# A change to a kernel

A Trainium2 kernel in raw Bass. Each change is traced through the code before it is run; then its result is given, and at the end why.

## The inputs

The reference program's inputs, by name, type and shape:

~~~text
L0_attn_x: float32 [8, 512, 256]
L0_attn_w_qkv: float32 [256, 768]
L0_attn_b_qkv: float32 [768]
L0_attn_w_out: float32 [256, 256]
L0_attn_b_out: float32 [256]
L0_ffn_wqkv: float32 [2, 256, 1536]
L0_ffn_q_scale: float32 [2, 64]
L0_ffn_k_scale: float32 [2, 64]
L0_ffn_wo: float32 [2, 512, 256]
L0_ffn_ln_g: float32 [2, 256]
L0_ffn_ln_b: float32 [2, 256]
L0_ffn_w1: float32 [2, 256, 1364]
L0_ffn_b1: float32 [2, 1364]
L0_ffn_w2: float32 [2, 682, 256]
L0_ffn_b2: float32 [2, 256]
~~~

## The kernel

This version passes the check below. Parts that the changes do not touch are left out, as marked.

~~~python
from contextlib import ExitStack
from dataclasses import dataclass
import numpy as np
import concourse.bass as bass
from concourse import mybir
F32 = mybir.dt.float32
F32R = mybir.dt.float32r
BF16 = mybir.dt.bfloat16
ALU = mybir.AluOpType
ACT = mybir.ActivationFunctionType
AX = mybir.AxisListType
P = 128
NEG = -1.0e30
MADE = 15
LN_EPS = 1e-5
NB, S, DM = 8, 512, 256
TB = S // P
KT = DM // P
AH, AD = 16, 16
HP = 4
AG = AH // HP
FH, FD = 8, 64
INNER = FH * FD
HID = 682
DEPTH = 2
def wait_apart(eng, K, sem, value):
    if not isinstance(value, int):
        value = eng.snap(eng.to_reg(value))
        eng.wait_ge(K["made"], MADE)
    eng.wait_ge(sem, value)
def constants(nc, ctx):
    sb = lambda name, shape, dt: ctx.enter_context(nc.sbuf_tensor(name, shape, dt))
    return {
# ... lines 34 to 39 left out
        "made": ctx.enter_context(nc.semaphore("const_made")),
    }
def make_constants(pool, k):
    made = k["made"]
    pool.memset(k["ident"][:, :], 0.0).then_inc(made, 1)
    pool.wait_ge(made, 1)
    pool.affine_select(out=k["ident"][:, :], in_=k["ident"][:, :], compare_op=ALU.not_equal, fill=1.0, base=0,
                       pattern=[[-1, P]], channel_multiplier=1).then_inc(made, 1)
    pool.memset(k["identb"][:, :], 0.0).then_inc(made, 1)
    pool.memset(k["window"][:, :, :], 0.0).then_inc(made, 1)
    pool.memset(k["window_sw"][:, :, :], 0.0).then_inc(made, 1)
    pool.wait_ge(made, 5)
    pool.affine_select(out=k["identb"][:, :], in_=k["identb"][:, :], compare_op=ALU.not_equal, fill=1.0, base=0,
                       pattern=[[-1, P]], channel_multiplier=1).then_inc(made, 1)
    for m, n, sign in ((k["window"], 1, -1), (k["window"], 0, 1)):
        pool.affine_select(out=m[:, n, :], in_=m[:, n, :], compare_op=ALU.is_ge, fill=NEG, base=0,
                           pattern=[[sign, P]], channel_multiplier=-sign).then_inc(made, 1)
    for at in (0, P // 2):
        pool.wait_ge(made, 8 + 4 * at // P)
        m = k["window_sw"][at:at + P // 2]
        pool.affine_select(out=m[:, 0, :], in_=m[:, 0, :], compare_op=ALU.is_ge, fill=NEG, base=at - P // 2,
                           pattern=[[1, P]], channel_multiplier=-1).then_inc(made, 1)
        pool.affine_select(out=m[:, 1, :], in_=m[:, 1, :], compare_op=ALU.is_ge, fill=NEG, base=P // 2 - at,
                           pattern=[[-1, P]], channel_multiplier=1).then_inc(made, 1)
    pool.wait_ge(made, 12)
    pool.memset(k["half"][:, :], -0.5).then_inc(made, 1)
    pool.memset(k["least"][:, 0:1], -1e-24).then_inc(made, 1)
    pool.memset(k["least"][:, 1:2], 1e-24).then_inc(made, 1)
    pool.wait_ge(made, MADE)
class Stage:
    def __init__(self, steps, ahead, opening, base, **engines):
        self.steps, self.ahead, self.opening, self.base, self.engines = steps, ahead, opening, base, engines
# ... lines 72 to 107 left out
PLACES = [
    dict(w=0, work=32768, xt=69632, Q=77888, K=98368, V=114752, rots=122944, xr=127040, negm=131136, mrow=135232,
         PT=140352, PS=156736, rr=162880, pick=166976, zt=172096, zh=180288, zl=188480, wo=196672),
    dict(w=131136, work=163968, xt=155712, Q=100416, K=0, V=16384, rots=200832, xr=94976, negm=40960, mrow=45056,
         PT=50688, PS=67072, rr=73216, pick=93696, zt=77312, zh=85504, zl=32768, wo=122944)]
class ZeroRows:
    def __init__(self, nc, ctx, rows):
        self.rows, self.tile = rows, ctx.enter_context(nc.sbuf_tensor("zero_row", [NB, DM // 4], F32))
        self.made, self.out = ctx.enter_context(nc.semaphore("zero_set")), ctx.enter_context(nc.semaphore("zero_out"))
    def set(self, dve):
        dve.memset(self.tile[:, :], 0.0).then_inc(self.made, 1)
    def store(self, sp):
        sp.wait_ge(self.made, 1)
# ... lines 121 to 125 left out
def first_attention(nc, ctx, K, at, banks, scr, w, xin, rows_out, zeros, ahead, x, w_qkv, b_qkv, w_out, b_out, dst):
    sb = lambda name, shape, dt=F32: ctx.enter_context(nc.sbuf_tensor("a_" + name, shape, dt))
    put = lambda offset, name, shape, dt=F32: at(offset, "a_" + name, shape, dt)
    sem = lambda name: ctx.enter_context(nc.semaphore("a_" + name))
# ... lines 130 to 134 left out
    part_f = put(65536, "part_f", [P, 2, S])
    qk_hi, qk_lo = put(49152, "qk_hi", [P, 4, S], F32R), put(57344, "qk_lo", [P, 4, S], F32R)
    ODD, SHIFT = 64, 63
    Q, Kk = put(77888, "Q", [P, AH // 2, S + P], F32R), put(98368, "K", [P, AH // 2, S], F32R)
    tri = put(205888, "tri", [P, 2, P], BF16)
    V = put(114752, "V", [P, TB, AH, 32])
    negm = sb("negm", [P, TB, AH])
# ... lines 142 to 148 stand in the diff
    NC = S // 32
    ot, on = put(196672, "ot", [P, NC, 32]), put(198720, "on", [P, NC, 32], F32R)
    zn, rc = put(200768, "zn", [P, NC, AD]), sb("rc", [P, NC])
    ztf = put(201792, "ztf", [P, S])
    zt = put(172096, "zt", [P, AG, S], F32R)
    xr = put(188480, "xr", [P, TB, DM])
    y, out = put(192576, "y", [P, TB, DM]), rows_out
    st, mv = sb("st", [P, TB, 6]), sb("mv", [P, TB, 2])
    ve, rs, nb, half = sb("ve", [P, TB]), sb("rs", [P, TB]), sb("nb", [P, TB]), K["half"]
    FB = banks.single[0:2]
# ... lines 159 to 163 left out
    MX = banks.double
    SC = banks.single[2:4]
# ... lines 166 to 168 left out
    x_in, front_full, front_free = sem("x_in"), sem("front_full"), sem("front_free")
    lo_done, v_done, xhi_done, xlo_done = sem("lo_done"), sem("v_done"), sem("xhi_done"), sem("xlo_done")
    parts_out = [sem(f"parts_out{n}") for n in range(2)]
# ... lines 172 to 181 left out
    out_done, stored = sem("out_done"), ahead.ready
    NF, NE = 10, 4
# ... lines 184 to 186 left out
    STEPS = parse("""
# ... lines 188 to 195 left out
    FIRST = [s for s in STEPS if s[0][0] == "f"]
    def sync(sp):
# ... lines 198 to 208 left out
        def do(name, i, b):
            if name == "f_x":
                if not isinstance(b, int):
                    sp.wait_ge(front_full, (b - 1) * NF + 2)
                    sp.dma_start(xin[:, :, :], x[b].rearrange("(t p) d -> p t d", p=P)).then_inc(x_in, 16)
            elif name == "f_qe":
                sp.wait_ge(front_free, b * NE + 1 + i)
                sp.dma_start(scr[b, 0, P * i:P * i + P], qk_hi[:, i, :].bitcast(F32)).then_inc(parts_out[i // 2], 16)
                sp.wait_ge(lo_done, b * 4 + 1 + i)
                sp.dma_start(scr[b, 1, P * i:P * i + P], qk_lo[:, i, :].bitcast(F32)).then_inc(parts_out[i // 2], 16)
            elif name == "f_load":
                wait_apart(sp, K, parts_out[i // 2], b * 64 + 64)
# ... lines 221 to 226 left out
                for t, dst_t, order in ((t0, Q, (0, 0, 1)), (t0 + 1, Kk, (0, 1, 0))):
                    for slot, part in enumerate(order):
# ... lines 229 to 232 left out
                                .then_inc(stacked[i], 16)
            elif name in ("mt", "f_mt"):
                sp.wait_ge(mrow_done, b * AG + i + 1)
                for hh in range(2):
                    at = ODD * hh + SHIFT
                    for p in range(PG):
# ... lines 239 to 247 stand in the diff
                sp.wait_ge(front_full, NB * NF)
                sp.wait_ge(stored, 16)
                ahead.first(sp)
            elif name == "nwo":
                sp.wait_ge(o_full, NB * AG)
                ahead.load_wo(sp)
            elif name == "end" and isinstance(b, int):
                sp.wait_ge(out_done, NB * TB)
                sp.dma_start(dst[NB - 1, 1:1 + S].rearrange("(t p) d -> p t d", p=P), out[:, :, :])\
                    .then_inc(ahead.last, 16)
                zeros.done(sp)
        return do
    def gpsimd(pool):
# ... lines 261 to 265 left out
        for n, at in enumerate((0, ODD)):
# ... lines 267 to 270 left out
        for n, at in enumerate((32, ODD + 32)):
            pool.memset(Kk[at:at + 32, :, :].bitcast(F32), 1.0).then_inc(stacks_set, 1)
            pool.wait_ge(stacks_set, n + 1)
        def do(name, i, b):
            if name == "xr":
                pool.wait_ge(y_done, b * TB)
                pool.dma_start(xr[:, :, :], x[b].rearrange("(t p) d -> p t d", p=P)).then_inc(xr_in, 16)
            elif name == "f_qe":
                pool.wait_ge(front_free, b * NE + 1 + i)
                pool.wait_ge(parts_out[i // 2], b * 64)
                pool.tensor_tensor(qk_lo[:, i, :], part_f[:, i % 2, :], qk_hi[:, i, :], ALU.subtract)\
                    .then_inc(lo_done, 1)
            elif name in ("ms", "f_ms"):
# ... lines 284 to 289 left out
            elif name == "z1" and i < AG - 1:
                wait_apart(pool, K, norm, b * 8 + 2 * i + 2)
                pool.tensor_copy(on[:, :, 0:AD], zn[:, :, :]).then_inc(zn_split, 1)
                pool.wait_ge(zn_split, b * 8 + 2 * i + 1)
                pool.tensor_tensor(on[:, :, AD:2 * AD], zn[:, :, :], on[:, :, 0:AD], ALU.subtract)\
# ... lines 295 to 303 left out
            elif name == "end" and not isinstance(b, int):
# ... lines 305 to 307 left out
        return do
    def scalar(act):
        nc.scalar.preload_act_table_set("natural_log_exp_and_others")
        def do(name, i, b):
            if name == "f_xe":
                for h in range(KT):
                    act.wait_ge(front_full, b * NF + h + 1)
# ... lines 315 to 320 stand in the diff
                    act.wait_ge(b_loaded, 64)
            elif name == "f_qe":
                act.wait_ge(front_full, b * NF + 3 + i)
                act.wait_ge(parts_out[i // 2], b * 64)
                nc.scalar.activation(qk_hi[:, i, :], QK_IN[i][:, :], ACT.Identity,
                                     bias=bqk[:, i:i + 1])
                act.wait_ge(lo_done, b * 4 + max(i - 1, 0))
# ... lines 328 to 332 left out
            elif name == "z3":
# ... lines 334 to 337 left out
            elif name == "end":
# ... lines 339 to 343 left out
            elif name in ("mt", "f_mt"):
# ... lines 345 to 347 left out
            elif name in ("st", "f_st"):
# ... lines 349 to 356 left out
            elif name == "ns":
                act.wait_ge(front_full, NB * NF)
                ahead.high(act, ahead_raw, i)
        return do
    def vector(dve):
# ... lines 362 to 366 left out
        def do(name, i, b):
# ... lines 368 to 389 left out
            elif name == "f_v":
                dve.wait_ge(b_loaded, 64)
                dve.wait_ge(v_set, 2)
                dve.wait_ge(front_full, b * NF + 7 + i)
# ... lines 394 to 408 left out
            elif name == "z1":
# ... lines 410 to 414 left out
                if i == AG - 1:
                    dve.wait_ge(norm, b * 8 + 2 * i + 2)
                    dve.tensor_copy(on[:, :, 0:AD], zn[:, :, :]).then_inc(zn_split, 1)
# ... lines 418 to 425 left out
            elif name == "out":
# ... lines 427 to 433 left out
                dve.bn_stats(st[:, i, :], y[:, i, :]).then_inc(stats, 1)
# ... lines 435 to 442 left out
    def tensor(pe):
# ... lines 444 to 450 left out
        def do(name, i, b):
            if name == "f_x":
                pe.wait_ge(x_in, b * 16 + 16)
                for h in range(KT):
# ... lines 455 to 459 left out
                    if isinstance(b, int):
                        pe.wait_ge(K["made"], 2)
# ... lines 462 to 464 left out
                    m.then_inc(front_full, 1)
            elif name == "f_qk":
# ... lines 467 to 481 left out
                m.then_inc(front_full, 1)
            elif name == "f_v":
# ... lines 484 to 500 left out
                m.then_inc(front_full, 1)
            elif name in ("sm", "f_sm"):
# ... lines 503 to 509 left out
                if i == 0:
                    pe.wait_ge(tri_set, 4)
                    pe.wait_ge(K["made"], MADE)
# ... lines 513 to 596 left out
                for g in range(AG):
                    pe.matmul(Y_IN[i][:, 0:DM], zt[:, g, tok], wo_hi[:, g, :],
                              start=(g == 0), stop=False)
                    m = pe.matmul(Y_IN[i][:, 0:DM], zt[:, g, tok], wo_lo[:, g, :],
                                  start=False, stop=(g == AG - 1))
                m.then_inc(y_full, 1)
        return do
# ... lines 604 to 610 stand in the diff
        self.nc, self.x, self.wqkv, self.wo_w, self.w = nc, x, wqkv, wo_w, w
        self.w_hi, self.w_lo = (t[:, :].rearrange("p (k n) -> p k n", k=KT) for t in w)
        self.wo_hi, self.wo_lo = (at(place["wo"] + 4096 * n, f"lw{lay}_wo{n}", [P, INNER // P, DM], F32R)
                                  for n in range(2))
        self.wo = at(place["rr"], f"lw{lay}_wo_raw", [P, INNER // P, DM], F32)
        self.xin = xin
        self.x_in, self.loaded, self.hi_done, self.lo_done = sem("x_in"), sem("loaded"), sem("hi_done"), sem("lo_done")
# ... lines 618 to 633 left out
    def low(self, dve, raw, n):
        dve.wait_ge(self.hi_done, n + 1)
        if n < KT:
            dve.tensor_tensor(self.w_lo[:, n, :], raw[n], self.w_hi[:, n, :], ALU.subtract).then_inc(self.lo_done, 1)
        else:
            dve.tensor_tensor(self.wo_lo[:, :, :], self.wo[:, :, :], self.wo_hi[:, :, :], ALU.subtract)\
                .then_inc(self.lo_done, 1)
def local_attention(nc, ctx, K, at, place, banks, sem, lay, before, own, ahead, rows_out, x, q_scale, k_scale, rot, dst):
    sb = lambda name, shape, dt=F32: ctx.enter_context(nc.sbuf_tensor(f"l{lay}_" + name, shape, dt))
    put = lambda spot, name, shape, dt=F32, off=0: at(place[spot] + off, f"l{lay}_" + name, shape, dt)
    w_hi, w_lo, wo_hi, wo_lo, xin, x_in = own.w_hi, own.w_lo, own.wo_hi, own.wo_lo, own.xin, own.x_in
# ... lines 645 to 656 left out
    pick = put("pick", "pick", [P, 2, P], F32R)
    V = put("V", "V", [P, TB, INNER])
    ones = put("pick", "ones", [P, FD], off=1024)
# ... lines 660 to 662 left out
    zt = put("zt", "zt", [P, INNER // P, S])
    zh, zl = put("zh", "zh", [P, INNER // P, S], F32R), put("zl", "zl", [P, INNER // P, S], F32R)
    xr, out = put("xr", "xr", [P, TB, DM]), rows_out
    FB = [banks.double[0][:, n, :] for n in range(2)]
    MX = [banks.double[1][:, n, :] for n in range(2)]
    SC = banks.single[0:2]
    OB, SB = banks.single[2:4]
    YB = [OB, SB]
    base, end = lay * NB, lay * NB + NB
# ... lines 672 to 674 left out
    front_full, hi_done = sem("front_full"), sem("hi_done")
# ... lines 676 to 685 left out
    xr_in, stored = sem("xr_in"), ahead.ready
    NF, QK_AT, T_AT, V_AT = 22, 2, 10, 18
    FREED = V_AT
    PAIRS, UNITS = FH // 2, FH // 2 * TB // 2
    STEPS = parse("""
        f_x:0 f_xe:0 st:0 sm:4 f_qk:0 f_qe:0 st:1 f_qk:1 ps:0 f_qe:1 f_iv:0 f_qk:2 sm:5 f_qe:2 st:2 f_qk:3
        f_qe:3 sm:6 pv:0 f_qk:4 f_iv:1 f_qe:4 f_qk:5 f_qe:5 sm:7 sv:0 z:0 st:3 f_qk:6 ps:1 f_iv:2 f_qe:6 zn:0
        mt:1 f_qk:7 f_qe:7 st:4 f_iv:3 pv:1 st:5 ps:2 sv:1 z:1 st:6 zn:1 f_t:0 f_te:0 zs:0 pv:2 sv:2 f_sm:0
        f_t:1 zs:1 z:2 f_te:1 st:7 zn:2 f_sm:1 f_t:2 pv:3 f_te:2 f_sm:2 ps:3 f_t:3 sv:3 f_te:3 f_sm:3 xr:0 zs:2
        z:3 f_v:0 zn:3 zs:3 f_v:1 f_v:2 f_mt:0 f_v:3 out:0""")
# ... lines 696 to 702 stand in the diff
                    sp.wait_ge(signal, count)
                for w in range(2):
                    for c in range(2):
                        sp.dma_start(rots[:, w, c, :, :], rot[w, c].rearrange("(t p) d -> p t d", p=P))\
                            .then_inc(rots_in, 16)
            elif name == "f_x":
                if not isinstance(b, int):
                    sp.wait_ge(front_full, (b - 1) * NF + 2)
                    sp.wait_ge(own.ready, 16 * NB - 16)
                    sp.wait_ge(own.last, 16)
                    sp.dma_start(xin[:, :, :], x[b - base].rearrange("(t p) d -> p t d", p=P)).then_inc(x_in, 16)
            elif name == "xr":
                sp.wait_ge(y_done, b * TB)
                sp.wait_ge(own.ready, 16 * NB - 16)
                sp.wait_ge(own.last, 16)
                sp.dma_start(xr[:, :, :], x[b - base].rearrange("(t p) d -> p t d", p=P)).then_inc(xr_in, 16)
            elif name == "nw":
                sp.wait_ge(front_full, end * NF)
                ahead.load(sp)
            elif name == "nx":
                sp.wait_ge(stored, 16)
                ahead.load_h(sp, 0)
            elif name == "out" and isinstance(b, int):
                sp.wait_ge(y_done, end * TB)
                sp.dma_start(dst[NB - 1, 1:1 + S].rearrange("(t p) d -> p t d", p=P), out[:, :, :])\
                    .then_inc(ahead.last, 16)
        return do
# ... lines 730 to 735 stand in the diff
                pool.wait_ge(*before.tables)
                pool.memset(ones[:, :], 1.0).then_inc(pick_zero, 1)
                pool.memset(pick[:, :, :].bitcast(F32), 0.0).then_inc(pick_zero, 1)
                pool.wait_ge(pick_zero, 2 * lay + 2)
                for hh in range(2):
                    for pp in range(2):
                        r = FD * hh + LOW * pp
                        pool.memset(pick[r:r + 1, pp, :].bitcast(F32), 1.0).then_inc(pick_set, 1)
                pool.wait_ge(pick_set, 4 * lay + 4)
            elif name == "f_qe":
# ... lines 746 to 749 left out
            elif name == "f_iv":
# ... lines 751 to 758 left out
            elif name == "ps":
# ... lines 760 to 763 left out
            elif name == "zs":
# ... lines 765 to 770 left out
            elif name == "nz":
                pool.wait_ge(front_full, end * NF)
                ahead.zero(pool)
            elif name == "nm":
                ahead.mix(pool)
        return do
    def scalar(act):
# ... lines 778 to 785 stand in the diff
                        .then_inc(hi_done, 1)
            elif name == "f_qe":
                w = i % 2
                act.wait_ge(front_full, b * NF + QK_AT + i + 1)
                if not (isinstance(b, int) and i < 2):
                    act.wait_ge(ss_raw, b * 8 + i - 1)
                nc.scalar.activation(sq[:, w, :], FB[w][:, :], ACT.Square).then_inc(sq_done, 1)
            elif name == "f_iv":
# ... lines 794 to 804 left out
            elif name == "f_v":
                if isinstance(b, int) and i == 0:
                    act.wait_ge(*before.values)
                act.wait_ge(front_full, b * NF + V_AT + i + 1)
                nc.scalar.activation(V[:, i, :], FB[i % 2][:, :], ACT.Identity).then_inc(v_done, 1)
            elif name == "f_te":
                if isinstance(b, int) and i == 0:
                    act.wait_ge(*before.queries)
                for w, dst_t in enumerate((QH, KH)):
                    act.wait_ge(front_full, b * NF + T_AT + 2 * i + w + 1)
                    nc.scalar.activation(dst_t[:, i, 0:S], FB[w][:, :], ACT.Identity).then_inc(hi_done, 1)
            elif name in ("mt", "f_mt"):
                act.wait_ge(mt_full, b * 2 + i + 1)
                nc.scalar.activation(mrow[:, i, 0:S], SB[:, :], ACT.Identity).then_inc(mrow_done, 1)
            elif name == "st":
# ... lines 820 to 841 left out
    def vector(dve):
# ... lines 843 to 855 left out
        def do(name, i, b):
            if name == "rot":
                rotary_factors()
            elif name == "set":
                dve.wait_ge(*before.queries)
                dve.wait_ge(*before.values)
# ... lines 862 to 911 left out
            elif name == "out":
                dve.wait_ge(xr_in, b * 16 + 16)
                dve.wait_ge(own.ready, 16 * NB - 16)
                dve.wait_ge(own.last, 16)
# ... lines 916 to 923 left out
    def tensor(pe):
# ... lines 925 to 935 left out
        def do(name, i, b):
            if name == "banks":
                pe.wait_ge(*before.scores)
            elif name == "f_x":
                pe.wait_ge(x_in, (b - base) * 16 + 16)
                if isinstance(b, int):
                    pe.wait_ge(*before.front)
                for h in range(KT):
# ... lines 944 to 948 left out
                    m.then_inc(front_full, 1)
            elif name == "f_qk":
                w, tok = i % 2, slice(P * (i // 2), P * (i // 2) + P)
                pe.wait_ge(own.lo_done, KT)
# ... lines 953 to 961 left out
                m.then_inc(front_full, 1)
            elif name == "f_t":
                pe.wait_ge(rotated, b * 8 + 8)
                for w in range(2):
# ... lines 966 to 969 left out
                    m.then_inc(front_full, 1)
            elif name == "f_v":
# ... lines 972 to 979 left out
                m.then_inc(front_full, 1)
            elif name in ("sm", "f_sm"):
# ... lines 982 to 984 left out
                if name == "f_sm" and i == 0 and isinstance(b, int):
                    pe.wait_ge(*before.maxima)
# ... lines 987 to 996 left out
            elif name in ("mt", "f_mt"):
# ... lines 998 to 1001 left out
                elif name == "f_mt":
                    pe.wait_ge(*before.sums)
# ... lines 1004 to 1063 left out
            elif name == "out":
                pe.wait_ge(zl_done, b * PAIRS + PAIRS)
                pe.wait_ge(own.lo_done, KT + 1)
# ... lines 1067 to 1075 left out
    left = Left(front=(v_done, end * TB), maxima=(max_done, 2 * end * UNITS), scores=(exp_done, 2 * end * UNITS),
                sums=(y_done, end * TB), queries=(sc_full, 2 * end * UNITS))
    return Stage(STEPS, FIRST, FIRST, base, sync=sync, gpsimd=gpsimd, scalar=scalar, vector=vector, tensor=tensor), left
class FeedForwardWeights:
    def __init__(self, nc, ctx, lay, at, place, w, h, x, ln_g, ln_b, w1_w, b1_w, w2_w, b2_w):
        sem = lambda name: ctx.enter_context(nc.semaphore(f"mw{lay}_" + name))
        sb = lambda name, shape: ctx.enter_context(nc.sbuf_tensor(f"mw{lay}_" + name, shape, F32))
        self.nc, self.h, self.x = nc, h, x
        self.ln_g, self.ln_b, self.w1_w, self.b1_w, self.w2_w, self.b2_w = ln_g, ln_b, w1_w, b1_w, w2_w, b2_w
        self.NF = HID // P
# ... lines 1086 to 1089 left out
        put = lambda spot, off, name, shape, dt=F32: at(place[spot] + off, f"mw{lay}_" + name, shape, dt)
# ... lines 1091 to 1095 left out
        self.w2 = put("work", 11776, "w2", [P, NT, DM])
# ... lines 1097 to 1100 left out
        self.mix_set, self.hi_done, self.lo_done = sem("mix_set"), sem("hi_done"), sem("lo_done")
# ... lines 1102 to 1106 left out
    def load(self, sp):
        NF, NT, TAIL, AT, b1 = self.NF, self.NT, self.TAIL, self.AT, self.b1
# ... lines 1109 to 1115 left out
        for at in (0, AT):
            sp.dma_start(self.w2[at:at + TAIL, NF, :], self.w2_w[full:HID]).then_inc(self.w2_loaded, 16)
        sp.dma_start(self.w2[TAIL:TAIL + 1, NF, :], self.b2_w.unsqueeze(0)).then_inc(self.w2_loaded, 16)
# ... lines 1119 to 1125 left out
    def zero(self, pool):
        pool.memset(self.w2[:, self.NF, :], 0.0).then_inc(self.w2_zero, 1)
        pool.memset(self.mix_raw[:, :, :], 0.0).then_inc(self.mix_zero, 1)
    def mix(self, pool):
        NF, TAIL, AT, MIX = self.NF, self.TAIL, self.AT, self.MIX
# ... lines 1131 to 1134 left out
    def high(self, act, n):
# ... lines 1136 to 1139 left out
        else:
# ... lines 1141 to 1146 left out
            copy(self.w2_hi[:, 0:NF, :], self.w2[:, 0:NF, :], ACT.Copy).then_inc(self.hi_done, 1)
            copy(self.w2_hi[0:MIX, NF, :], self.w2[0:MIX, NF, :], ACT.Copy).then_inc(self.hi_done, 1)
    def low(self, dve, n):
        gam = self.gam
        if n < KT:
            dve.wait_ge(self.hi_done, n + 1)
            dve.scalar_tensor_tensor(out=self.w_lo[:, n, :], in0=self.w_raw[:, n, :], scalar=gam[:, n:n + 1],
                                     in1=self.w_hi[:, n, :], op0=ALU.mult, op1=ALU.subtract).then_inc(self.lo_done, 1)
        else:
            for k in range(KT):
                dve.wait_ge(self.hi_done, KT + k + 1)
                dve.scalar_tensor_tensor(out=self.mix_lo[:, k, :], in0=self.mix_raw[:, k, :], scalar=gam[:, k:k + 1],
                                         in1=self.mix_hi[:, k, :], op0=ALU.mult, op1=ALU.subtract)\
                    .then_inc(self.lo_done, 1)
            dve.wait_ge(self.hi_done, 2 * KT + 2)
            NF, MIX = self.NF, self.MIX
            dve.tensor_tensor(self.w2_lo[:, 0:NF, :], self.w2[:, 0:NF, :], self.w2_hi[:, 0:NF, :], ALU.subtract)\
                .then_inc(self.lo_done, 1)
            dve.tensor_tensor(self.w2_lo[0:MIX, NF, :], self.w2[0:MIX, NF, :], self.w2_hi[0:MIX, NF, :], ALU.subtract)\
                .then_inc(self.lo_done, 1)
def feed_forward(nc, ctx, K, at, place, raw_at, banks, sem, lay, before, own, ahead, rows_out, x, residual, dst):
    sb = lambda name, shape, dt=F32: ctx.enter_context(nc.sbuf_tensor(f"m{lay}_" + name, shape, dt))
    put = lambda spot, off, name, shape, dt=F32: at(place[spot] + off, f"m{lay}_" + name, shape, dt)
    last = residual is not None
    base, end = lay * NB, lay * NB + NB
    NF, TAIL, AT, MIX, NT = own.NF, own.TAIL, own.AT, own.MIX, own.NT
    w_raw, mix_raw, b1, bet, h, h_in = own.w_raw, own.mix_raw, own.b1, own.bet, own.h, own.h_in
    w_hi, w_lo, mix_hi, mix_lo, w2_hi, w2_lo = own.w_hi, own.w_lo, own.mix_hi, own.mix_lo, own.w2_hi, own.w2_lo
    if ahead is not None:
        ahead_raw = at(raw_at, f"m{lay}_ahead_raw", [P, KT, 3 * INNER], F32)
    hn = put("work", 32256, "hn", [P, TB, DM])
    st, mv = sb("st", [P, TB, 6]), sb("mv", [P, TB, 2])
# ... lines 1179 to 1183 left out
    xr = put("work", 4096, "xr", [P, TB, DM])
# ... lines 1185 to 1189 left out
    AB = [[banks.double[1][:, n, :] for n in range(2)], banks.single[0:2]]
    WB = [b[:, :].rearrange("p (t d) -> p t d", t=2) for b in banks.single[2:4]]
# ... lines 1192 to 1194 left out
    normed, turned, hi_done, lo_done = sem("normed"), sem("turned"), sem("hi_done"), sem("lo_done")
    w1_done, gate_done, hid_done = sem("w1_done"), sem("gate_done"), sem("hid_done")
    upper_done, lower_done, tail_done = sem("upper_done"), sem("lower_done"), sem("tail_done")
    w2_done, y_done, xr_in, res_in, stored = (
        sem("w2_done"), sem("y_done"), sem("xr_in"), sem("res_in") if last else None,
        sem("stored") if last else ahead.ready)
    last_stored = sem("last_stored") if last else ahead.last
# ... lines 1202 to 1205 left out
    STEPS = parse("""
        f_n:0 w1:2 h:2 f_m:0 w2:0 w1:3 w2:1 w1:4 h:3 h:4 f_in:0 xr:0 f_t:0 w1:5 w2:2 h:5 w2:3 w2:4 f_te:0 w2:5
        y:0 f_w1:0 f_h:0 f_w1:1 fin:0 f_h:1""")
    FIRST = [s for s in STEPS if s[0] in ("f_n", "f_m", "f_in", "f_t", "f_te", "f_w1", "f_h")]
    def sync(sp):
        def do(name, i, b):
            if name == "f_in":
                sp.wait_ge(normed, b * TB)
                sp.wait_ge(own.ready, 16 * NB - 16)
                sp.wait_ge(own.last, 16)
                own.load_h(sp, b - base)
            elif name == "banks":
                sp.wait_ge(own.lo_done, 2 * KT + 2)
                sp.wait_ge(bias_full, lay + 1)
            elif name == "xr":
                sp.wait_ge(y_done, b * TB)
                sp.wait_ge(own.ready, 16 * NB - 16)
                sp.wait_ge(own.last, 16)
                sp.dma_start(xr[:, :, :], x[b - base, 1:1 + S].rearrange("(t p) d -> p t d", p=P))\
                    .then_inc(xr_in, 16)
                if last:
# ... lines 1227 to 1232 stand in the diff
                sp.wait_ge(stored, 16)
                ahead.first(sp)
            elif name == "nwo":
                sp.wait_ge(w2_done, end * NT)
                ahead.load_wo(sp)
            elif name == "fin" and isinstance(b, int):
                if last:
                    sp.wait_ge(out_done, NB * TB)
                else:
                    sp.wait_ge(y_done, end * TB)
                sp.dma_start(dst[NB - 1].rearrange("(t p) d -> p t d", p=P), out[:, :, :])\
# ... lines 1244 to 1247 left out
    def gpsimd(pool):
        def do(name, i, b):
            if name == "set":
                pool.wait_ge(*before.queries)
                pool.memset(hid_hi[:, NF, :].bitcast(F32), 1.0).then_inc(ones_set, 1)
            elif name == "f_n":
# ... lines 1254 to 1260 left out
            elif name in ("h", "f_h") and i < NF:
# ... lines 1262 to 1264 left out
            elif name == "xr" and last:
                pool.wait_ge(xr_in, b * 16 + 16)
                pool.wait_ge(res_in, (b - base) * 16 + 16)
                pool.tensor_tensor(xr[:, :, :], xr[:, :, :], res[:, :, :], ALU.add).then_inc(res_done, 1)
# ... lines 1269 to 1280 left out
            elif name == "fin" and last:
                pool.wait_ge(stored, 16 * NB - 16)
        return do
    def scalar(act):
        def do(name, i, b):
# ... lines 1286 to 1310 left out
            elif name in ("h", "f_h"):
                rows = P if i < NF else TAIL
                act.wait_ge(hid_done, b * NT + i + 1)
                if name == "f_h" and isinstance(b, int) and i == 0:
                    act.wait_ge(*before.queries)
                if not isinstance(b, int) or b > 0:
                    act.wait_ge(w2_done, b * NT + (i + 1 - NT if name == "f_h" else 0))
# ... lines 1318 to 1324 left out
    def vector(dve):
        def do(name, i, b):
            if name == "w":
                dve.wait_ge(bias_full, lay + 1)
                dve.wait_ge(own.loaded, 80)
# ... lines 1330 to 1336 left out
            elif name == "f_n":
# ... lines 1338 to 1340 left out
                for t in range(TB):
                    dve.bn_stats(st[:, t, :], h[:, t, :]).then_inc(stats, 1)
# ... lines 1343 to 1346 left out
            elif name == "f_te":
                for k in range(KT):
                    dve.wait_ge(hi_done, b * KT + k + 1)
                    dve.tensor_tensor(ht_lo[:, k, :], FB[k][:, :], ht_hi[:, k, :], ALU.subtract)\
                        .then_inc(lo_done, 1)
# ... lines 1352 to 1368 left out
            elif name == "y":
                if not last:
                    dve.wait_ge(xr_in, b * 16 + 16)
                    dve.wait_ge(own.ready, 16 * NB - 16)
                    dve.wait_ge(own.last, 16)
# ... lines 1374 to 1389 left out
            elif name == "fin" and last:
                dve.wait_ge(rstd2_done, 2 * (b - base) + 2)
                dve.wait_ge(own.ready, 16 * NB - 16)
                dve.wait_ge(own.last, 16)
# ... lines 1394 to 1397 left out
            elif name == "ns":
                ahead.low(dve, [ahead_raw[:, k, :] for k in range(KT)], i)
        return do
    def tensor(pe):
# ... lines 1402 to 1405 left out
        def do(name, i, b):
            if name == "banks":
                pe.wait_ge(*before.sums)
            elif name == "w":
                pe.wait_ge(*before.maxima)
                pe.wait_ge(own.mix_set, 2)
                pe.wait_ge(own.loaded, 80)
# ... lines 1413 to 1422 left out
            elif name == "f_t":
                pe.wait_ge(normed, b * TB + TB)
                if isinstance(b, int):
                    pe.wait_ge(*before.front)
                for k in range(KT):
                    if not isinstance(b, int):
                        pe.wait_ge(lo_done, b * KT + k - 1)
                    for t in range(TB):
                        m = pe.transpose(FB[k][:, P * t:P * t + P], hn[:, t, P * k:P * k + P],
                                         K["ident"][:, :])
                    m.then_inc(turned, 1)
            elif name in ("w1", "f_w1"):
                if i == 0:
                    pe.wait_ge(own.lo_done, 2 * KT)
                    pe.wait_ge(lo_done, b * KT + 1)
                if name == "f_w1" and isinstance(b, int):
                    if i == 0:
                        pe.wait_ge(bias_done, 2 * lay + 2)
                    else:
                        pe.wait_ge(*before.scores)
                pe.wait_ge(hid_done, b * NT + max(i - 1, 0))
                if i < NF:
                    for f in range(KT):
                        if i == 0 and f == KT - 1:
                            pe.wait_ge(lo_done, b * KT + KT)
# ... lines 1448 to 1456 left out
            elif name == "w2":
                if i == 0:
                    pe.wait_ge(own.lo_done, 2 * KT + 2)
# ... lines 1460 to 1482 left out
    left = Left(front=(lo_done, end * KT), maxima=(hid_done, end * NT - 1), scores=(hid_done, end * NT),
                sums=(y_done, end * TB), queries=(w1_done, end * NT), values=(w1_done, end * NT),
                tables=(w2_done, end * NT))
    return Stage(STEPS, FIRST, (), base, sync=sync, gpsimd=gpsimd, scalar=scalar, vector=vector, tensor=tensor), left
def rotary():
# ... lines 1488 to 1491 left out
    freqs = np.concatenate([freqs, freqs], -1)
    base = (half + np.float32(0.4 * FD)) / np.float32(1.4 * FD)
    power = (t - np.float32(S // 2)) / np.float32(P // 2)
    scale = base[None, :].astype(np.float64) ** power[:, None].astype(np.float64)
    scale = np.concatenate([scale, scale], -1)
    cos, sin = np.cos(freqs.astype(np.float64)), np.sin(freqs.astype(np.float64))
# ... lines 1498 to 1533 stand in the diff
         "L0_ffn_q_scale", "L0_ffn_k_scale", "L0_ffn_wo", "L0_ffn_ln_g", "L0_ffn_ln_b", "L0_ffn_w1", "L0_ffn_b1",
         "L0_ffn_w2", "L0_ffn_b2", "rot"]
def program(nc, t, out):
    dram = lambda name, shape: nc.dram_tensor(name, shape, F32, kind="Internal").ap()
    scr = dram("qk_parts", [NB, 2, 4 * P, S])
    after_first = dram("after_first", [NB, S + 1, DM])
    after_attn = [dram(f"after_attn{i}", [NB, S + 1, DM]) for i in range(DEPTH)]
    after_layer = dram("after_layer", [NB, S + 1, DM])
    with ExitStack() as ctx:
        K = constants(nc, ctx)
        zeros = ZeroRows(nc, ctx, after_attn)
        banks = Banks(nc, ctx)
        start = -(-nc.sbuf_base // 32) * 32
        ctx.enter_context(nc.sbuf_tensor("room", [P, ROOM // 4], F32))
        at = lambda offset, name, shape, dt: nc.alloc_sbuf_tensor_at(name, shape, dt, offset=start + offset)
        xin, rows_out = at(24576, "xin", [P, TB, DM], F32), at(28672, "rows_out", [P, TB, DM], F32)
        w = [[at(PLACES[i]["w"] + 12288 * n, f"w{i}{n}", [P, KT * 3 * INNER], F32R) for n in range(2)]
# ... lines 1551 to 1557 left out
        stage, left = first_attention(nc, ctx, K, at, banks, scr, w[0], xin, rows_out, zeros, local[0], t["L0_attn_x"],
# ... lines 1559 to 1561 left out
        for i in range(DEPTH):
            stage, left = local_attention(nc, ctx, K, at, PLACES[i], banks, shared(nc, ctx, "l_", local_sems), i, left,
                                          local[i], feed[i], rows_out, inputs[i][:, 1:], t["L0_ffn_q_scale"][i],
                                          t["L0_ffn_k_scale"][i], t["rot"], after_attn[i])
            stages.append(stage)
            last = i == DEPTH - 1
            stage, left = feed_forward(nc, ctx, K, at, PLACES[i], None if last else PLACES[i + 1]["work"] + 16384, banks,
                                       shared(nc, ctx, "m_", feed_sems), i, left, feed[i],
# ... lines 1570 to 1597 left out
~~~

## The check

Each version is built for the chip and then run in the instruction-level simulator with its race detector on. The run must end, and the outputs must be finite and agree with the reference within bounds. A version can fail by a data race, a semaphore race, a deadlock, NaN or inf, wrong values, a read of memory that it has not written, or a refusal by the build. The simulator fills memory that was never written with NaN and refuses most reads of bytes that still belong to an earlier tile. The race detector takes semaphore waits and drains, with what follows from them, as order. Queue order serves between TensorE's matmuls and transposes, except in the row-tile case below; on another engine it does not order a compute instruction's write after an earlier compute instruction's read, whatever the distance. It also counts as data races, when nothing orders them, two engines on one PSUM bank and 32-partition quadrant, reads included; two matmuls from different row tiles of one tiling mode into one bank and quadrant; and two Pool instructions in which different Q7 cores both read or both write the same 16 partitions, the cores being counted from each operand's start partition. A wait on an engine's compute instruction covers its earlier compute instructions. Most reads of SBUF or PSUM bytes last written under another tensor's name are refused, padding included.

## Change 1, to the kernel above

~~~diff
--- before.py
+++ after.py
@@ -142,7 +142,7 @@
     mrow = put(122944, "mrow", [HP, AG, S], F32R)
     QOFF = [0, 512, 896, 1152]
     PT = put(131136, "PT", [P, 2, HP, 1280])
-    ahead_raw = [t[:, 0:3, :].rearrange("p m s -> p (m s)").bitcast(F32) for t in (qk_hi, qk_lo)]
+    ahead_raw = [put(offset, f"ahead{k}", [P, 3 * INNER])[:, :] for k, offset in enumerate((40960, 69632))]
     room = PT[:, 0].rearrange("p h q -> p (h q)")
     w_raw = room[:, 0:KT * 3 * DM].rearrange("p (k n) -> p k n", k=KT)
     wo = room[:, KT * 3 * DM:KT * 3 * DM + AG * DM].rearrange("p (g n) -> p g n", g=AG)
@@ -239,9 +239,6 @@
                         sp.dma_start(Q[at:at + 1, PG * i + p, 0:S].bitcast(F32),
                                      mrow[2 * p + hh:2 * p + hh + 1, i, :].bitcast(F32)).then_inc(m_in[i], 16)
             elif name == "nw":
-                for n in range(2):
-                    sp.wait_ge(parts_out[n], NB * 64)
-                sp.wait_ge(lo_done, NB * 4)
                 ahead.load(sp, ahead_raw)
                 zeros.store(sp)
             elif name == "nx":
@@ -315,6 +312,7 @@
                     nc.scalar.activation(xt_hi[:, h, :], FB[h][:, :], ACT.Identity)\
                         .then_inc(xhi_done, 1)
                 if isinstance(b, int):
+                    act.wait_ge(K["made"], MADE)
                     for kt in range(KT):
                         act.wait_ge(w_loaded[kt], 16)
                         nc.scalar.activation(w_hi[:, kt, :], w_raw[:, kt, :], ACT.Copy).then_inc(w_split, 1)
@@ -604,7 +602,7 @@
     left = Left(front=(max_done, NB * MU), maxima=(max_done, NB * MU), scores=(y_done, NB * TB),
                 sums=(exp_done, 2 * NB * EU), queries=(sc_full, 2 * NB * EU), values=(o_full, NB * AG),
                 tables=(o_full, NB * AG), rots=((m_in[0], NB * 64), (m_in[1], NB * 64)))
-    return Stage(STEPS, FIRST, FIRST, 0, sync=sync, gpsimd=gpsimd, scalar=scalar, vector=vector, tensor=tensor), left
+    return Stage(STEPS, FIRST, FIRST + [("nw", 0)], 0, sync=sync, gpsimd=gpsimd, scalar=scalar, vector=vector, tensor=tensor), left
 class LocalWeights:
     def __init__(self, nc, ctx, lay, at, place, w, xin, x, wqkv, wo_w):
         sem = lambda name: ctx.enter_context(nc.semaphore(f"lw{lay}_" + name))
@@ -696,7 +694,7 @@
     FIRST = [s for s in STEPS if s[0][0] == "f"]
     def sync(sp):
         def do(name, i, b):
-            if name == "rot":
+            if name == "rl":
                 sp.dma_start(scales[:, 0, :], q_scale.partition_broadcast(P)).then_inc(rots_in, 16)
                 sp.dma_start(scales[:, 1, :], k_scale.partition_broadcast(P)).then_inc(rots_in, 16)
                 for signal, count in before.rots:
@@ -730,6 +728,7 @@
     def gpsimd(pool):
         def do(name, i, b):
             if name == "edge":
+                pool.wait_ge(own.lo_done, KT)
                 pool.memset(xt_hi[:, 1, 0:1].bitcast(F32), 0.0).then_inc(small, 1)
                 pool.memset(xt_lo[:, 1, 0:1].bitcast(F32), 0.0).then_inc(small, 1)
             elif name == "pick":
@@ -778,8 +777,9 @@
         def do(name, i, b):
             if name == "tab":
                 nc.scalar.preload_act_table_set("natural_log_exp_and_others")
-                act.wait_ge(K["made"], MADE)
             elif name == "f_xe":
+                if isinstance(b, int):
+                    act.wait_ge(own.lo_done, KT)
                 for h in range(KT):
                     act.wait_ge(front_full, b * NF + h + 1)
                     nc.scalar.activation(xt_hi[:, h, h:S + h], FB[h][:, :], ACT.Identity)\
@@ -1227,6 +1227,7 @@
                     sp.dma_start(res[:, :, :], residual[b - base, 1:1 + S]
                                  .rearrange("(t p) d -> p t d", p=P)).then_inc(res_in, 16)
             elif name == "nw":
+                sp.wait_ge(*before.sums)
                 ahead.load(sp, [ahead_raw[:, k, :] for k in range(KT)])
             elif name == "nx":
                 sp.wait_ge(normed, end * TB)
@@ -1498,36 +1499,27 @@
     return np.stack([np.stack([cos * scale, sin * scale]), np.stack([cos / scale, sin / scale])]).astype(np.float32)
 JOINS = [
     parse("""
-        nw:0 sm:27 st:8 mt:2 st:9 pv:0 st:10 sm:28 sm:29 st:11 sm:30 st:12 ns:0 ms:2 sm:31 z0:0 st:13 xr:0 st:14 mt:3
-        ms:3 z1:0 pv:1 nx:0 st:15 st:16 st:17 ms:4 st:18 ns:1 st:19 z2:0 st:20 st:21 ms:5 z0:1 st:22 z1:1 z3:0 st:23 pv:2
-        ms:6 z2:1 ms:7 z0:2 z1:2 pv:3 z0:3 z3:1 z2:2 z1:3 z3:2 z2:3 z3:3 nwo:0 ns:2 out:0 out:1 out:2 out:3 end:0
-        +rot:0 +tab:0 +edge:0 +set:0 +pick:0
-        +f_x:0 +f_xe:0 +f_qk:0 +f_qe:0 +f_qk:1 +f_qe:1 +f_iv:0 +f_qk:2 +f_qe:2 +f_qk:3
-            +f_qe:3 +f_qk:4 +f_iv:1 +f_qe:4 +f_qk:5 +f_qe:5 +f_qk:6 +f_iv:2 +f_qe:6
-            +f_qk:7 +f_qe:7 +f_iv:3 +f_t:0 +f_te:0 +f_sm:0
-            +f_t:1 +f_te:1 +f_sm:1 +f_t:2 +f_te:2 +f_sm:2 +f_t:3 +f_te:3 +f_sm:3
-            +f_v:0 +f_v:1 +f_v:2 +f_mt:0 +f_v:3 +banks:0"""),
+        nx:0 +rl:0 sm:27 st:8 mt:2 st:9 pv:0 st:10 sm:28 ns:0 sm:29 st:11 sm:30 st:12 ns:1 ms:2 sm:31 +edge:0 z0:0 st:13
+        xr:0 st:14 mt:3 +f_x:0 ms:3 z1:0 pv:1 +f_xe:0 st:15 st:16 +rot:0 +f_qk:0 st:17 +f_qe:0 ms:4 st:18 +f_qk:1 st:19
+        +f_qe:1 z2:0 st:20 +f_iv:0 st:21 +f_qk:2 ms:5 z0:1 st:22 +f_qe:2 z1:1 z3:0 st:23 +f_qk:3 pv:2 +f_qe:3 ms:6 z2:1
+        +f_iv:1 ms:7 z0:2 z1:2 +f_qk:4 pv:3 +f_qe:4 z0:3 z3:1 +f_qk:5 z2:2 z1:3 z3:2 z2:3 +f_qe:5 +f_iv:2 z3:3 +f_qk:6
+        nwo:0 out:0 +f_qe:6 out:1 +f_qk:7 out:2 out:3 +f_qe:7 +f_iv:3 end:0 +pick:0 +set:0 ns:2 +f_t:0 +f_te:0 +f_sm:0
+        +f_t:1 +f_te:1 +f_sm:1 +f_t:2 +f_te:2 +f_sm:2 +f_t:3 +f_te:3 +f_sm:3 +f_v:0 +f_v:1 +f_v:2 +f_mt:0 +f_v:3
+        +banks:0"""),
     parse("""
-        nw:0 st:0 sm:4 st:1 ps:0 sm:5 st:2 sm:6 pv:0 sm:7 sv:0 z:0 st:3 ps:1 nz:0 zn:0
-            mt:1 st:4 pv:1 st:5 ps:2 sv:1 z:1 st:6 zn:1 zs:0 ns:0 pv:2 sv:2 nx:0
-            zs:1 z:2 st:7 zn:2 pv:3 ps:3 nm:0 sv:3 zs:2 ns:1 xr:0
-            z:3 zn:3 zs:3 ns:2 out:0 +set:0
-        +f_n:0 +f_m:0 +w:0 +f_t:0 +f_te:0 +f_w1:0 +f_h:0 +f_w1:1 +f_h:1 +banks:0"""),
+        nx:0 nz:0 nw:0 st:0 sm:4 +f_n:0 st:1 ps:0 sm:5 st:2 sm:6 pv:0 +f_m:0 sm:7 sv:0 z:0 st:3 ps:1 zn:0 mt:1 +f_t:0 st:4
+        +f_te:0 pv:1 st:5 ps:2 sv:1 z:1 nm:0 +w:0 st:6 zn:1 zs:0 ns:0 pv:2 sv:2 zs:1 z:2 st:7 zn:2 pv:3 ps:3 +set:0 sv:3
+        zs:2 ns:1 z:3 zn:3 zs:3 +f_w1:0 +f_w1:1 ns:2 out:0 +f_h:0 +f_h:1 +banks:0 +nw:0"""),
     parse("""
-        nw:0 w1:2 h:2 w2:0 w1:3 w2:1 w1:4 h:3 h:4 xr:0 w1:5 w2:2 h:5 nx:0 ns:0 ns:1 w2:3 w2:4 w2:5 nwo:0
-            y:0 fin:0 ns:2
-        +rot:0 +tab:0 +edge:0 +set:0 +pick:0
-        +f_x:0 +f_xe:0 +f_qk:0 +f_qe:0 +f_qk:1 +f_qe:1 +f_iv:0 +f_qk:2 +f_qe:2 +f_qk:3
-            +f_qe:3 +f_qk:4 +f_iv:1 +f_qe:4 +f_qk:5 +f_qe:5 +f_qk:6 +f_iv:2 +f_qe:6
-            +f_qk:7 +f_qe:7 +f_iv:3 +f_t:0 +f_te:0 +f_sm:0
-            +f_t:1 +f_te:1 +f_sm:1 +f_t:2 +f_te:2 +f_sm:2 +f_t:3 +f_te:3 +f_sm:3
-            +f_v:0 +f_v:1 +f_v:2 +f_mt:0 +f_v:3 +banks:0"""),
+        nx:0 +rl:0 w1:2 +edge:0 h:2 ns:0 w2:0 w1:3 ns:1 +f_x:0 +f_xe:0 w2:1 +rot:0 w1:4 h:3 +f_qk:0 h:4 xr:0 +f_qe:0 w1:5
+        +f_qk:1 +tab:0 +f_qe:1 w2:2 h:5 +f_iv:0 +f_qk:2 w2:3 +f_qe:2 +f_qk:3 w2:4 +f_qe:3 +f_iv:1 w2:5 +f_qk:4 nwo:0 y:0
+        +f_qe:4 fin:0 +f_qk:5 +f_qe:5 +f_iv:2 ns:2 +pick:0 +set:0 +f_qk:6 +f_qe:6 +f_qk:7 +f_qe:7 +f_iv:3 +f_t:0 +f_te:0
+        +f_sm:0 +f_t:1 +f_te:1 +f_sm:1 +f_t:2 +f_te:2 +f_sm:2 +f_t:3 +f_te:3 +f_sm:3 +f_v:0 +f_v:1 +f_v:2 +f_mt:0 +f_v:3
+        +banks:0"""),
     parse("""
-        nw:0 st:0 sm:4 st:1 ps:0 sm:5 st:2 sm:6 pv:0 sm:7 sv:0 z:0 st:3 ps:1 nz:0 zn:0
-            mt:1 st:4 pv:1 st:5 ps:2 sv:1 z:1 st:6 zn:1 zs:0 ns:0 pv:2 sv:2 nx:0
-            zs:1 z:2 st:7 zn:2 pv:3 ps:3 nm:0 sv:3 zs:2 ns:1 xr:0
-            z:3 zn:3 zs:3 ns:2 out:0 +set:0
-        +f_n:0 +f_m:0 +w:0 +f_t:0 +f_te:0 +f_w1:0 +f_h:0 +f_w1:1 +f_h:1 +banks:0"""),
+        nx:0 nz:0 nw:0 st:0 sm:4 +f_n:0 st:1 ps:0 sm:5 st:2 sm:6 pv:0 +f_m:0 sm:7 sv:0 z:0 st:3 ps:1 zn:0 mt:1 +f_t:0 st:4
+        +f_te:0 pv:1 st:5 ps:2 sv:1 z:1 nm:0 +w:0 st:6 zn:1 zs:0 ns:0 pv:2 sv:2 zs:1 z:2 st:7 zn:2 pv:3 ps:3 +set:0 sv:3
+        zs:2 ns:1 z:3 zn:3 zs:3 +f_w1:0 +f_w1:1 ns:2 out:0 +f_h:0 +f_h:1 +banks:0"""),
     parse("""w1:2 h:2 w2:0 w1:3 w2:1 w1:4 h:3 h:4 xr:0 w1:5 w2:2 h:5 w2:3 w2:4 w2:5 y:0 fin:0"""),
 ]
 NAMES = ["L0_attn_x", "L0_attn_w_qkv", "L0_attn_b_qkv", "L0_attn_w_out", "L0_attn_b_out", "L0_ffn_wqkv",
~~~

### Trace

1. Hunks in order.
 - `ahead_raw` in `first_attention`: was views of `qk_hi`/`qk_lo`, becomes new tensors `a_ahead0/1` at 40960 and 69632, each [128, 1536] F32 = 6144 B.
 - First `nw`: drops the waits on `parts_out` and `lo_done`.
 - ACT: the `K["made"]` wait moves from local `tab` to first `f_xe`.
 - First stage: `opening` gains `("nw", 0)`.
 - SP: local `rot` becomes `rl`.
 - `edge` (Pool) and `f_xe` (ACT) gain `own.lo_done, KT`.
 - Feed `nw` gains `before.sums`.
 - JOINS 0 to 3 are reordered.

2. New raw tensors. Spans are 40960..47104 and 69632..75776. Printed neighbours: `qk_hi` 49152..57344, `qk_lo` 57344..65536, `part_f` 65536..69632, `Q` from 77888. `part_f` ends exactly at 69632. Does another first-stage tensor live in either span? Lines 130 to 134 hold the remaining offsets and are left out; no printed tensor overlaps. The element shape [128, 1536] matches the old rearranged view, so `ahead.load(sp, ahead_raw)` receives APs of the same shape, writes and reads being under the new name.

3. Removed waits. They protected `qk_hi`/`qk_lo`, which the raw load no longer touches. Do later local writes into `work` (32768..69632) still follow the scratch DMAs of batch 7? SP `f_load` waits `parts_out[i // 2]` to b*64+64 = 512 before the loads that raise `stacked`. If PE's `sm` waits on `stacked` (its lines are not printed), then `max_done`, then `pe.wait_ge(*before.front)`, then `front_full`, then ACT's `sq` write form a chain. The `stacked` wait itself is left out; nothing printed contradicts it.

4. `edge` and `f_xe`. Local `xt` starts at 69632, over `a_ahead1`. DVE's `low` reads raw and increments `lo_done`; `pool.wait_ge(own.lo_done, KT)` and the ACT wait put the new writes after both reads. In JOINS[0], `ns:0` and `ns:1` precede `+edge:0` and `+f_xe:0`, so neither wait sits in front of its own producer. Order is closed by those two lines.

5. `rl`. `rots` at 122944, 2·2·4·64·4 = 4096 B, covers `mrow[:, 0:2]`. The loop `for signal, count in before.rots` waits `m_in[0]` and `m_in[1]` at 512, after all DMA reads of those rows. JOINS[0] and JOINS[2] both carry `+rl:0` before `+rot:0`, so the DVE step has a producer.

6. `K["made"]` and `tab`. ACT now waits MADE in the first batch's `f_xe`, before any local or feed step, so later reads of constants are covered. JOINS[0] loses `+tab:0`, but the first stage already preloaded `natural_log_exp_and_others`. JOINS[2] keeps `+tab:0`, after `w1:5`.

7. Feed `nw` in JOINS[1]. Raw sits at 163968 + 16384 = 180352, 12288 B, over local 0's `zh` (180288) and `zl` (188480). `before.sums` is `(y_done, end * TB)`; y_done comes after the output matmuls that read `zh`/`zl`, so the load follows them. For that to be reached, `y_done` must complete, which makes local `out:0` worth following.

8. Local `out:0` in the join, batch 7 of local 0 (base 0). DVE runs `dve.wait_ge(xr_in, b * 16 + 16)`, value 128. Who increments `xr_in`? Only SP's branch `elif name == "xr":`, once per call, by 16. `STEPS` has one `xr:0`, and it is not in `FIRST` because its name does not begin with f, so it runs for the current batch.

9. Count by hand. The loop's first trip, b = 0, gives 16; b = 3 gives 64; its last trip, b = 6, gives 112. Batch 7 is the join's: `out` with an integer `b` stores `dst[NB - 1]`. The old JOINS[1] had `ns:1 xr:0 z:3`, supplying 128.

10. Is `xr:0` still in the new JOINS[1]? Its lines run `nx:0 nz:0 nw:0 st:0 ... +f_te:0 pv:1 ... nm:0 +w:0 ... +set:0 sv:3`, then `zs:2 ns:1 z:3 zn:3 zs:3 +f_w1:0 +f_w1:1 ns:2 out:0 +f_h:0 +f_h:1 +banks:0 +nw:0`. No `xr:0` occurs. JOINS[3] lacks it as well; JOINS[0], JOINS[2] and JOINS[4] still have theirs, but those are first-attention and feed steps with other semaphores. Could an unprinted caller add it? Then the old list would have loaded twice, so the printed lists say no. DVE stops at 112 < 128.

11. What hangs with it. `y_done` stays below `end * TB` = 32, so SP's local `out` and then `+nw:0` wait too, and the feed stage never gets past local 0. The engines wait on each other without end.

12. Another place in the same join: `nx:0` now precedes `nw:0` on SP. `nx` waits only `stored` at 16 and calls `ahead.load_h(sp, 0)`; `front_full, end * NF` comes later in `nw`. If `h` shares bytes with `xin`, the load would be unordered with PE's batch-7 `f_x` read. Feed `nx`, which waits `normed` before `ahead.first`, hints at such sharing. The construction of `h` (lines 1551 to 1557) and `load_h` are left out, so this remains a possible race, not an established one.

13. Weighing. The missing `xr:0` is established by printed lines and holds on every schedule: the last batch of the first local layer waits for 128 on a semaphore that ends at 112. The possible race on `h` would occur earlier in time but depends on left-out lines. The forecast is that the run stops without finishing, with the race as the second candidate.

Verdict before the run: it deadlocks (chance of passing: 4 in 100).

### Result

The version failed with a data race.

~~~text
RaceCondition: Single-core race (core 0)
WRITE(xin_49) without proper synchronization with prior op READ(xin_49) which is PE instruction #6165, but this WRITE is only synchronized with PE instructions through #6164. The current op is SDMA packets on HWDGE queue of SP (qSPDynamicHW) engines 0,1,2,3,4,5,6,7,8,9,10,11,12,13,14,15 (#631 on engine 0).
Prior Instruction I-7105 :  PE Matmult wait:S[l_v_done]>=R[PE_tmp_7102] out=[dt.float32@d0_set:[[1024, 128], [1, 128]]] in=[dt.float32@ident_set:[[128, 128], [1, 128]], dt.float32@xin_49_set:[[1024, 128], [1, 128]]] start_tensor_calc=True stop_tensor_calc=True is_transpose=True tile_size=(128, 128) tile_position=(0, 0) 
Current Instruction I-625 :  SP DMACopy wait:S[mw0_ready]>=16 out=[dt.float32@xin_49_set:[[1024, 128], [256, 4], [1, 128]]] in=[dt.float32@after_attn0_set+256:[[256, 128], [32768, 4], [1, 128]]] queue=qSPDynamicHW mode=Copy oob_is_err=True cce_op=AluOpType.bypass single_packet=False ant_dge_precooked=True  update:S[mw0_h_in]+=16
~~~

## Trying a fix

Step 12 found this: `h` is `xin_49`, I-625 is `load_h` behind only `mw0_ready` >= 16, and I-7105 is batch 7's unguarded PE transpose. `nx` needs the `front_full` wait that `nw:0` formerly supplied, in both joins. Step 10's missing `xr:0` also needs restoring in JOINS[1] and JOINS[3].

~~~diff
--- before.py
+++ after.py
@@ -720,4 +720,5 @@
             elif name == "nx":
                 sp.wait_ge(stored, 16)
+                sp.wait_ge(front_full, end * NF)
                 ahead.load_h(sp, 0)
             elif name == "out" and isinstance(b, int):
@@ -1510,5 +1511,5 @@
         nx:0 nz:0 nw:0 st:0 sm:4 +f_n:0 st:1 ps:0 sm:5 st:2 sm:6 pv:0 +f_m:0 sm:7 sv:0 z:0 st:3 ps:1 zn:0 mt:1 +f_t:0 st:4
         +f_te:0 pv:1 st:5 ps:2 sv:1 z:1 nm:0 +w:0 st:6 zn:1 zs:0 ns:0 pv:2 sv:2 zs:1 z:2 st:7 zn:2 pv:3 ps:3 +set:0 sv:3
-        zs:2 ns:1 z:3 zn:3 zs:3 +f_w1:0 +f_w1:1 ns:2 out:0 +f_h:0 +f_h:1 +banks:0 +nw:0"""),
+        zs:2 ns:1 xr:0 z:3 zn:3 zs:3 +f_w1:0 +f_w1:1 ns:2 out:0 +f_h:0 +f_h:1 +banks:0 +nw:0"""),
     parse("""
         nx:0 +rl:0 w1:2 +edge:0 h:2 ns:0 w2:0 w1:3 ns:1 +f_x:0 +f_xe:0 w2:1 +rot:0 w1:4 h:3 +f_qk:0 h:4 xr:0 +f_qe:0 w1:5
@@ -1520,5 +1521,5 @@
         nx:0 nz:0 nw:0 st:0 sm:4 +f_n:0 st:1 ps:0 sm:5 st:2 sm:6 pv:0 +f_m:0 sm:7 sv:0 z:0 st:3 ps:1 zn:0 mt:1 +f_t:0 st:4
         +f_te:0 pv:1 st:5 ps:2 sv:1 z:1 nm:0 +w:0 st:6 zn:1 zs:0 ns:0 pv:2 sv:2 zs:1 z:2 st:7 zn:2 pv:3 ps:3 +set:0 sv:3
-        zs:2 ns:1 z:3 zn:3 zs:3 +f_w1:0 +f_w1:1 ns:2 out:0 +f_h:0 +f_h:1 +banks:0"""),
+        zs:2 ns:1 xr:0 z:3 zn:3 zs:3 +f_w1:0 +f_w1:1 ns:2 out:0 +f_h:0 +f_h:1 +banks:0"""),
     parse("""w1:2 h:2 w2:0 w1:3 w2:1 w1:4 h:3 h:4 xr:0 w1:5 w2:2 h:5 w2:3 w2:4 w2:5 y:0 fin:0"""),
 ]
~~~

`front_full` reaches `end * NF` through front steps that precede the join, so the new wait cannot block its producer, and `load_h` then follows every PE read of `xin`. The restored `xr:0` brings `xr_in` from 112 to 128 for batch 7. The remaining risk is hidden: the early `+f_te:0` writes buffers whose earlier readers stand in left-out lines, and JOINS[2] puts `+edge:0` before its producer `ns:1`. A pass is somewhat likelier than not. Chance of passing: 58 in 100.

The patched version deadlocked.

~~~text
DeadlockException: Deadlock detected!
simulate(): machine quiescent with 13 timeline(s) still parked — deadlock:
  Core 0: DVE waits for ACT, ACT waits for PE, PE waits for DVE.
  The program has branches, so an instruction said to be still to come may never run.
  Core 0: DVE is stuck at I-4588 (TensorScalarPtr, kernel.py:1364): m_gate_done (Sem232) is 0 and must be >= 1. ACT I-2847 (Activation, kernel.py:1308) would add 1, but comes 2 instructions after I-2846, where ACT is stuck; 23 more instructions would add to it.
  Core 0: ACT is stuck at I-2846 (EventSemaphore, just before kernel.py:1308): m_w1_done (Sem231) is 0 and must be >= 1. PE I-8151 (Matmult, kernel.py:1407) would add 1, but comes 13 instructions after I
~~~

### A second try, on top of the first

The first fault is gone; this deadlock had been hidden behind it. The message, cut before PE's wait is named, has DVE waiting for `m_gate_done`, ACT for `m_w1_done`, and PE for DVE. PE's `f_w1:0` demands `own.lo_done` at `2 * KT` = 4. `ns:0` and `ns:1` raise it once each; the next two come from the `mix_lo` loop of `ns:2`, which the changed JOINS[1] lists after `+f_w1:0`. DVE, likely inside its own `f_w1` step, never reaches it. A repair can list `ns:2` first. Placing both `f_w1` steps after `out:0` also restores their old order against the output's reads. JOINS[3] has the same order. In JOINS[2], `+edge:0` waits for `own.lo_done` ahead of `ns:0` and `ns:1`, so it moves behind them, as in JOINS[0].

~~~diff
--- before.py
+++ after.py
@@ -1511,7 +1511,7 @@
         nx:0 nz:0 nw:0 st:0 sm:4 +f_n:0 st:1 ps:0 sm:5 st:2 sm:6 pv:0 +f_m:0 sm:7 sv:0 z:0 st:3 ps:1 zn:0 mt:1 +f_t:0 st:4
         +f_te:0 pv:1 st:5 ps:2 sv:1 z:1 nm:0 +w:0 st:6 zn:1 zs:0 ns:0 pv:2 sv:2 zs:1 z:2 st:7 zn:2 pv:3 ps:3 +set:0 sv:3
-        zs:2 ns:1 xr:0 z:3 zn:3 zs:3 +f_w1:0 +f_w1:1 ns:2 out:0 +f_h:0 +f_h:1 +banks:0 +nw:0"""),
+        zs:2 ns:1 xr:0 z:3 zn:3 zs:3 ns:2 out:0 +f_w1:0 +f_h:0 +f_w1:1 +f_h:1 +banks:0 +nw:0"""),
     parse("""
-        nx:0 +rl:0 w1:2 +edge:0 h:2 ns:0 w2:0 w1:3 ns:1 +f_x:0 +f_xe:0 w2:1 +rot:0 w1:4 h:3 +f_qk:0 h:4 xr:0 +f_qe:0 w1:5
+        nx:0 +rl:0 w1:2 h:2 ns:0 w2:0 w1:3 ns:1 +edge:0 +f_x:0 +f_xe:0 w2:1 +rot:0 w1:4 h:3 +f_qk:0 h:4 xr:0 +f_qe:0 w1:5
         +f_qk:1 +tab:0 +f_qe:1 w2:2 h:5 +f_iv:0 +f_qk:2 w2:3 +f_qe:2 +f_qk:3 w2:4 +f_qe:3 +f_iv:1 w2:5 +f_qk:4 nwo:0 y:0
         +f_qe:4 fin:0 +f_qk:5 +f_qe:5 +f_iv:2 ns:2 +pick:0 +set:0 +f_qk:6 +f_qe:6 +f_qk:7 +f_qe:7 +f_iv:3 +f_t:0 +f_te:0
@@ -1521,5 +1521,5 @@
         nx:0 nz:0 nw:0 st:0 sm:4 +f_n:0 st:1 ps:0 sm:5 st:2 sm:6 pv:0 +f_m:0 sm:7 sv:0 z:0 st:3 ps:1 zn:0 mt:1 +f_t:0 st:4
         +f_te:0 pv:1 st:5 ps:2 sv:1 z:1 nm:0 +w:0 st:6 zn:1 zs:0 ns:0 pv:2 sv:2 zs:1 z:2 st:7 zn:2 pv:3 ps:3 +set:0 sv:3
-        zs:2 ns:1 xr:0 z:3 zn:3 zs:3 +f_w1:0 +f_w1:1 ns:2 out:0 +f_h:0 +f_h:1 +banks:0"""),
+        zs:2 ns:1 xr:0 z:3 zn:3 zs:3 ns:2 out:0 +f_w1:0 +f_h:0 +f_w1:1 +f_h:1 +banks:0"""),
     parse("""w1:2 h:2 w2:0 w1:3 w2:1 w1:4 h:3 h:4 xr:0 w1:5 w2:2 h:5 w2:3 w2:4 w2:5 y:0 fin:0"""),
 ]
~~~

`ns:2` now runs before any step that waits for its count: `lo_done` passes 4 on DVE, PE reaches `w1_done`, ACT `gate_done`, and DVE its product. The tail `+f_w1:0 +f_h:0 +f_w1:1 +f_h:1` is the order of the passing version. What remains is unseen code: the loop of the first feed stage and JOINS[2], where `+rl:0` and the local front write early over regions whose readers are left out. A pass is more likely than not. Chance of passing: 62 in 100.

The patched version passed the check.

The run confirms the `front_full` wait, the restored `xr:0` and the new step order together; the patched version was not run on a chip. It cures both faults. The load now waits for the same count as `nw`, and the `f_w1` steps stand after `out:0` again; listing `ns:2` before `+f_w1:0` would satisfy the `own.lo_done` count, untested. No run shows that `xr:0` or moving `+edge:0` was needed. That DVE stood inside `f_w1` and that PE waited for `own.lo_done` were inferred: the lines around DVE's stuck instruction are left out, and the message is cut before it names PE's wait.

## Why change 1 failed

The check decides the race: a DMA write needs an order, by semaphore waits or drains and what follows from them, after an engine's earlier compute read of the same bytes. Before the change `nw:0` led the list, so SP had passed its `sp.wait_ge(front_full, end * NF)` when it reached `nx:0`. The wait on `stored` marks a finished output store and says nothing of PE's read. The Trainium skill's page "Trainium Architecture — The Big Picture" calls unsynced concurrent access to the same memory a real hazard, so a chip could transpose the wrong rows (not run).

The deadlock has a second rule. Each engine takes a join's steps in list order, so a step that waits for a count must not stand ahead of the step that raises it when the producer's engine must first get past work that waits on the first step's results. The old lists kept `ns:2` ahead of `+f_w1:0`, which protected that wait.

The trace in hindsight. Step 12 found the race but left it as only possible, because the construction of `h` is not printed. Step 13 then ranked the hang first. Yet the missing `xr:0` stops DVE only in `out:0`, while the load sits at the head of the join, so if `h` is `xin`, the race is met first.

Printed code leaned that way: `FeedForwardWeights` takes `h` as an argument instead of placing it, and one `xin` is allocated in `program` and kept by `LocalWeights` as `self.xin`. The lines that build `h` are left out; the message settles the point.

The trace forecast a deadlock and missed the one that ran. Step 10 quoted `+f_w1:0 +f_w1:1 ns:2 out:0` while looking only for `xr:0`, and no step set PE's `own.lo_done` wait beside it. Step 4 made that comparison for `+edge:0` in JOINS[0] alone.

The counting in steps 8 to 10 stands, and the patched version has `xr:0` in both lists; that hang itself was not run. With the deadlock explained above, DVE stops before `ns:2`, which the changed list puts before `out:0`, so the stop at 112 that steps 10 and 13 forecast would not be reached.

To carry over. When a step list is reordered, check for each moved step which earlier step on the same engine held a wait it relied on, as `nx` relied on the `front_full` wait in `nw`, and whether the step that raises its count still comes before it, as `ns:2` must before `f_w1:0`. A producer later in the list is harmless if its engine can reach it without the results of the waiting step or of any step behind that one on the same engine. Rank two faults by which one the run meets first, which here their places in the list show.
